# A change to a kernel

A Trainium2 kernel in raw Bass. Each change is traced through the code before it is run; then its result is given, and at the end why.

## The inputs

From the reference program:

~~~python
kernel_name = 'mk_gnn_preln_d4_gnn_r32_c58b31'
~~~

The reference program's inputs, by name, type and shape:

~~~text
x: float32 [50000, 128]
src: int32 [25000]
dst: int32 [25000]
edge_type_9: int32 [25000]
L0_gnn_W_msg: float32 [128, 128]
L0_gnn_b_msg: float32 [128]
L0_gnn_edge_embed: float32 [9, 128]
L0_gnn_W_ih: float32 [384, 128]
L0_gnn_W_hh: float32 [384, 128]
L0_gnn_b_ih: float32 [384]
L0_gnn_b_hh: float32 [384]
L1_gnn_W: float32 [128, 128]
L1_gnn_virtual_node: float32 [1, 128]
L2_gnn_coeffs_t: float32 [3]
L2_gnn_lin_weight: float32 [3, 128, 128]
L2_gnn_lin_bias: float32 [3, 128]
L2_gnn_att_src: float32 [3, 1, 4, 32]
L2_gnn_att_dst: float32 [3, 1, 4, 32]
L3_gnn_W1_l: float32 [128, 128]
L3_gnn_b1: float32 [128]
L3_gnn_W1_r: float32 [128, 128]
L3_gnn_W2_l: float32 [128, 128]
L3_gnn_b2: float32 [128]
L3_gnn_W2_r: float32 [128, 128]
~~~

## The kernel

This version passes the check below. Parts that the changes do not touch are left out, as marked.

~~~python
import concourse.bass as bass
from concourse import mybir
from concourse.alu_op_type import AluOpType as ALU
from contextlib import ExitStack
F32 = mybir.dt.float32
I32 = mybir.dt.int32
BF16 = mybir.dt.bfloat16
ACT = mybir.ActivationFunctionType
AX_X = mybir.AxisListType.X
P = 128
D = 128
NODES = 50000
# ... lines 13 to 16 left out
GROUP = 4
# ... lines 18 to 36 left out
def held(eng, reg, value):
    if isinstance(value, int):
        return value
    eng.reg_add(reg, value, 0)
    return eng.snap(reg)
def due(value):
    return not isinstance(value, int) or value > 0
# ... lines 44 to 228 left out
def edge_pass(nc, K, tag, table, sums, width, norm, node_stream=None, mean=False, into=False):
# ... lines 230 to 232 left out
    with ExitStack() as st:
# ... lines 234 to 265 left out
        if node_stream == "colsum":
            nr = c.sb(n("node_rn"), [P, PER, GROUP * 2]); nh = c.sb(n("node_h"), [P, PER, GROUP * D])
# ... lines 268 to 274 left out
        if stream:
            @block.sync
            def _(sp):
                rows = rows_by_group(table, D)
                def load(i, m):
# ... lines 280 to 285 left out
                    sp.dma_start(nx[:, m, :], rows[:, bass.ds(q * (GROUP * D), GROUP * D)]).then_inc(s_nx[m], 16)
# ... lines 287 to 293 left out
        def _(pool):
            reg = pool.alloc_register(n("pool_count"))
# ... lines 296 to 298 left out
            def gather_index(i, half):
                a = half * HALF
                pool.tensor_copy(gi[:, a:a + HALF], K["src_idx"][:, bass.ds(i * RING + a, HALF)]).then_inc(s_gi, 1)
            def gather(i, k):
# ... lines 303 to 306 left out
                idx_count = held(pool, reg, i * 2 + k // HALF + 1)
                pool.wait_ge(s_start, 1)
                pool.wait_ge(s_gi, idx_count)
                if due(count):
                    count = held(pool, reg, count)
# ... lines 312 to 320 left out
            def body(i):
                last = isinstance(i, int) and i == STEPS - 1
                for k in range(RING):
                    if k % HALF == 0:
# ... lines 325 to 333 left out
                        pool.tensor_copy(si[:, k:k + HALF],
                                         idx[:, bass.ds(i * RING + k, HALF)]).then_inc(s_si, 1)
                    if not last:
                        gather(i + 1, k)
                    idx_count = held(pool, reg, i * 2 + k // HALF + 1)
# ... lines 339 to 342 left out
                    run_count = held(pool, reg, i * RING + k + 1)
# ... lines 344 to 347 left out
                    if into:
                        if k >= HALF or due(i):
                            turn = held(pool, reg, sc0 + (i * 16 + 16 if k >= HALF else i * 16))
# ... lines 351 to 367 left out
        def _(v):
            reg = v.alloc_register(n("vector_count"))
# ... lines 370 to 374 left out
            def node_group(i, m):
# ... lines 376 to 380 left out
                count = held(v, reg, q + 1)
# ... lines 382 to 387 left out
                v.tensor_copy(K["node_mv"][:, bass.ds(q * (2 * GROUP), 2 * GROUP)], nmv[:, m, :]).then_inc(s_nu, 1)
            def body(i):
                for half in (0, 1):
                    a = half * HALF
                    u = i * 2 + half
                    if norm:
# ... lines 394 to 397 left out
                        count = held(v, reg, u + 1)
# ... lines 399 to 411 left out
                    for k in range(a, a + HALF):
# ... lines 413 to 421 left out
                        same = K["same"][:, bass.ds(col, 1)]
# ... lines 423 to 425 left out
                        if onehot:
                            if due(col):
                                v.wait_ge(s_hot, col)
                            v.scalar_tensor_tensor(run[:, k, D:width], prev[:, D:width], same,
                                                   K["onehot"][:, bass.ds(col, 1), :].rearrange("p a t -> p (a t)"),
                                                   ALU.mult, ALU.add).then_inc(s_hot, 1)
                        if mean:
# ... lines 433 to 435 left out
                            v.tensor_scalar(res[:, k, :], run[:, k, :], K["inv_edge"][:, bass.ds(col, 1)], None,
                                            ALU.mult).then_inc(s_res, 1)
                        if node_stream == "colsum":
                            if due(col):
                                v.wait_ge(s_ac, col)
                            v.scalar_tensor_tensor(acc[:], h[:, k, :], K["valid"][:, bass.ds(col, 1)], acc[:],
# ... lines 442 to 460 left out
        if norm:
            @block.scalar
            def _(act):
                reg = act.alloc_register(n("act_count"))
                def node_group(i, m):
# ... lines 466 to 469 left out
                    act.copy(nr[:, m, :], K["node_rn"][:, bass.ds(q * (2 * GROUP), 2 * GROUP)]).then_inc(s_nr, 1)
# ... lines 471 to 526 left out
def finish_stats(nc, K, tag):
    with ExitStack() as st:
        c = Ctx(nc, st)
        sd = c.sb(f"{tag}_sd", [P, TILES])
        s_sd = c.sem(f"{tag}_sd_done"); s_v = c.sem(f"{tag}_rstd_done")
        block = c.phase()
        mv = K["node_mv"][:].rearrange("p (j t) -> p j t", t=2)
        rn = K["node_rn"][:].rearrange("p (j t) -> p j t", t=2)
        @block.scalar
        def _(act):
            act.activation(sd[:], mv[:, :, 1], ACT.Sqrt, bias=K["eps"][:, 0:1]).then_inc(s_sd, 1)
        @block.vector
        def _(v):
            v.wait_ge(s_sd, 1)
            v.reciprocal(rn[:, :, 0], sd[:]).then_inc(s_v, 1)
            v.wait_ge(s_v, 1)
            v.scalar_tensor_tensor(rn[:, :, 1], mv[:, :, 0], -1.0, rn[:, :, 0], ALU.mult, ALU.mult)
def gru_nodes(nc, K, x_in, x_out):
    with ExitStack() as st:
        c = Ctx(nc, st)
        x = c.sb("gru_x", [P, GROUP, GROUP * D]); ag = c.sb("gru_sum", [P, GROUP, GROUP, WIDE])
        rn = c.sb("gru_rn", [P, GROUP, 2 * GROUP])
        hn = c.sb("gru_hn", [P, 2, GROUP * D]); hT = c.sb("gru_hT", [P, 2, GROUP * D])
        aT = c.sb("gru_aT", [P, 2, GROUP * D]); cT = c.sb("gru_cT", [STACK, 2, GROUP * D], BF16)
        cb = c.sb("gru_counts", [P, 2, GROUP, STACK], BF16); ident_b = c.sb("gru_ident", [P, P], BF16)
        r = c.sb("gru_r", [P, 2, GROUP * D]); z = c.sb("gru_z", [P, 2, GROUP * D])
        t = c.sb("gru_t", [P, 2, GROUP * D]); u = c.sb("gru_u", [P, 2, GROUP * D])
        nn = c.sb("gru_n", [P, 2, GROUP * D]); d = c.sb("gru_d", [P, 2, GROUP * D])
        e = c.sb("gru_e", [P, 2, GROUP * D]); hw = c.sb("gru_new", [P, 2, GROUP * D])
        xo = c.sb("gru_xo", [P, GROUP, GROUP * D])
        bs = c.sb("gru_bn", [P, GROUP, GROUP, 6]); mv = c.sb("gru_mv", [P, GROUP, 2 * GROUP])
        pA, pB, pO, pR, pZ, pI, pH = (c.ps(f"gru_p{k}", [P, GROUP * D]) for k in "ABORZIH")
        pC = c.ps("gru_pC", [STACK, GROUP * D], BF16)
        s_x = [c.sem(f"gru_x_in{k}") for k in range(GROUP)]
        s_a = [c.sem(f"gru_sum_in{k}") for k in range(GROUP)]
        s_o = [c.sem(f"gru_out{k}") for k in range(GROUP)]
        s_rn = c.sem("gru_rn_done"); s_hn = c.sem("gru_hn_done"); s_ta = c.sem("gru_h_transposed")
        s_tb = c.sem("gru_sum_transposed"); s_tc = c.sem("gru_counts_transposed")
        s_hT = c.sem("gru_hT_done"); s_aT = c.sem("gru_aT_done"); s_cT = c.sem("gru_cT_done")
        s_hi = c.sem("gru_counts_high"); s_lo = c.sem("gru_counts_low")
        s_gr = c.sem("gru_gate_r"); s_gh = c.sem("gru_gate_h"); s_gi = c.sem("gru_gate_i"); s_gz = c.sem("gru_gate_z")
        s_r = c.sem("gru_r_done"); s_z = c.sem("gru_z_done"); s_t = c.sem("gru_t_done"); s_u = c.sem("gru_u_done")
        s_n = c.sem("gru_n_done"); s_d = c.sem("gru_d_done"); s_e = c.sem("gru_e_done"); s_h = c.sem("gru_new_done")
        s_to = c.sem("gru_new_transposed"); s_xo = c.sem("gru_xo_done"); s_bn = c.sem("gru_bn_done")
        s_mv = c.sem("gru_mv_done"); s_st = c.sem("gru_stats_done")
        s_k = c.sem("gru_const")
        zero = c.sb("gru_zero", [P, GROUP * D]); s_zero = c.sem("gru_zero_ready"); s_clr = c.sem("gru_cleared")
        block = c.phase()
        xr, ar, xw = rows_by_group(x_in, D), rows_by_group(K["ag_wide"], WIDE), rows_by_group(x_out, D)
        clear = rows_by_group(K["ag"], D)
        W = GROUP * D
        @block.sync
        def _(sp):
            def store(q, k):
                sp.wait_ge(s_xo, q + 1)
                sp.dma_start(xw[:, bass.ds(q * W, W)], xo[:, k, :]).then_inc(s_o[k], 16)
            def body(i):
                for k in range(GROUP):
                    q = i * GROUP + k
                    if due(q - GROUP + 1):
                        sp.wait_ge(s_xo, q - GROUP + 1)
                        sp.wait_ge(s_hn, q - GROUP + 1)
                    sp.dma_start(x[:, k, :], xr[:, bass.ds(q * W, W)]).then_inc(s_x[k], 16)
                    if due(q - GROUP + 1):
                        sp.wait_ge(s_tb, q - GROUP + 1)
                        sp.wait_ge(s_lo, q - GROUP + 1)
                    sp.dma_start(ag[:, k, :, :], ar[:, bass.ds(q * (GROUP * WIDE), GROUP * WIDE)]
                                 .rearrange("p (j w) -> p j w", w=WIDE)).then_inc(s_a[k], 16)
                    if not due(q):
                        sp.wait_ge(s_zero, 1)
                    sp.dma_start(clear[:, bass.ds(q * W, W)], zero[:]).then_inc(s_clr, 16)
                    if due(q - 2):
                        store(q - 3, (k - 3) % GROUP)
            looped(sp, body, GROUPS // GROUP)
            for q in range(GROUPS - 3, GROUPS):
                store(q, q % GROUP)
            for k in range(GROUP):
                sp.wait_ge(s_o[k], 16 * (GROUPS // GROUP))
            sp.wait_ge(s_clr, 16 * GROUPS)
        @block.gpsimd
# ... lines 607 to 616 stand in the diff
                if due(q - 1):
                    n3 = held(pool, reg, q - 1)
                    pool.wait_ge(s_k, 1)
                    pool.wait_ge(s_ta, n3)
                for j in range(GROUP):
                    ins = pool.tensor_scalar(hn[:, k % 2, j * D:(j + 1) * D], x[:, k, j * D:(j + 1) * D],
                                             rn[:, k, 2 * j:2 * j + 1], rn[:, k, 2 * j + 1:2 * j + 2],
                                             ALU.mult, ALU.add)
                ins.then_inc(s_hn, 1)
            def mix(q, b):
                pool.wait_ge(s_n, q + 1)
                pool.tensor_tensor(d[:, b, :], hT[:, b, :], nn[:, b, :], ALU.subtract).then_inc(s_d, 1)
                pool.wait_ge(s_d, q + 1)
                pool.wait_ge(s_z, q + 1)
                if due(q - 1):
                    pool.wait_ge(s_h, q - 1)
                pool.tensor_tensor(e[:, b, :], d[:, b, :], z[:, b, :], ALU.mult).then_inc(s_e, 1)
            def body(i):
                for k in range(GROUP):
                    q = i * GROUP + k
                    normalise(i, q, k)
                    if due(q - 1):
                        mix(q - 2, k % 2)
            looped(pool, body, GROUPS // GROUP)
            mix(GROUPS - 2, 0)
            mix(GROUPS - 1, 1)
        @block.scalar
        def _(act):
            def gates(q, b):
                act.wait_ge(s_gr, q + 1)
                act.activation(r[:, b, :], pR[:], ACT.Sigmoid, bias=K["b_rz"][:, 0:1]).then_inc(s_r, 1)
                act.wait_ge(s_u, q + 1)
                if due(q - 1):
                    act.wait_ge(s_h, q - 1)
                act.activation(nn[:, b, :], u[:, b, :], ACT.Tanh, bias=K["b_n"][:, 0:1]).then_inc(s_n, 1)
                act.wait_ge(s_gz, q + 1)
                if due(q - 1):
                    act.wait_ge(s_e, q - 1)
                act.activation(z[:, b, :], pZ[:], ACT.Sigmoid, bias=K["b_rz"][:, 1:2]).then_inc(s_z, 1)
            def copies(q, b):
                act.wait_ge(s_tb, q + 1)
                if due(q - 1):
                    act.wait_ge(s_gz, q - 1)
                act.activation(aT[:, b, :], pB[:], ACT.Identity).then_inc(s_aT, 1)
                act.wait_ge(s_ta, q + 1)
                if due(q - 1):
                    act.wait_ge(s_d, q - 1)
                act.activation(hT[:, b, :], pA[:], ACT.Relu).then_inc(s_hT, 1)
            def body(i):
                for k in range(GROUP):
                    q = i * GROUP + k
                    copies(q, k % 2)
                    if due(q):
                        gates(q - 1, (k - 1) % 2)
            looped(act, body, GROUPS // GROUP)
            gates(GROUPS - 1, 1)
        @block.vector
        def _(v):
            reg = v.alloc_register("gru_vector")
            v.tensor_copy(ident_b[:], K["ident"][:]).then_inc(s_k, 1)
            v.memset(zero[:], 0.0).then_inc(s_zero, 1)
            def split(i, q, k):
                counts = ag[:, k, :, D:WIDE].unsqueeze(2).to_broadcast([P, GROUP, SPLIT, SLOTS])
                high, low = (cb[:, k % 2, :, a:a + STACK // 2].rearrange("p j (n t) -> p j n t", t=SLOTS)
                             for a in (0, STACK // 2))
                v.wait_ge(s_a[k], i * 16 + 16)
                if due(q - 1):
                    v.wait_ge(s_tc, q - 1)
                v.tensor_copy(high, counts).then_inc(s_hi, 1)
                v.wait_ge(s_hi, q + 1)
                v.tensor_tensor(low, counts, high, ALU.subtract).then_inc(s_lo, 1)
            def new(q, b):
                v.wait_ge(s_e, q + 1)
                if due(q - 1):
                    v.wait_ge(s_to, q - 1)
                v.tensor_tensor(hw[:, b, :], e[:, b, :], nn[:, b, :], ALU.add).then_inc(s_h, 1)
            def copy_counts(q, b):
                v.wait_ge(s_tc, q + 1)
                if due(q - 1):
                    v.wait_ge(s_gz, q - 1)
# ... lines 697 to 711 left out
            def stats(q, k):
# ... lines 713 to 716 left out
                count = held(v, reg, q + 1)
                v.wait_ge(s_k, 1)
# ... lines 719 to 723 left out
                v.tensor_copy(K["node_mv"][:, bass.ds(q * (2 * GROUP), 2 * GROUP)], mv[:, k, :]).then_inc(s_st, 1)
# ... lines 725 to 747 left out
        def _(pe):
# ... lines 749 to 766 left out
                    pe.wait_ge(s_xo, q)
                for j in range(GROUP):
                    ins = pe.transpose(pO[:, j * D:(j + 1) * D], hw[:, b, j * D:(j + 1) * D], ident[:])
                ins.then_inc(s_to, 1)
            def gates(q, b, more=True):
                pe.wait_ge(s_aT, q + 1)
                pe.wait_ge(s_cT, q + 1)
                pe.wait_ge(s_hT, q + 1)
                for p, g, parts, done, free in ((pR, 0, "hic", s_gr, s_r), (pH, 2, "h", s_gh, s_t),
                                                (pI, 2, "ic", s_gi, s_u), (pZ, 1, "hic", s_gz, s_z)):
                    if due(q):
                        pe.wait_ge(free, q)
                    for part in parts:
                        w, rhs = {"h": (K["w_hh"], hT), "i": (K["w_in"], aT), "c": (K["emb_in"], cT)}[part]
                        ins = pe.matmul(p[:], w[:, g * D:(g + 1) * D], rhs[:, b, :],
                                        start=(part == parts[0]), stop=(part == parts[-1]))
                    ins.then_inc(done, 1)
                    if p is pR and more:
                        turn_counts(q + 1, 1 - b)
                    if p is pH and due(q):
                        back(q - 1, 1 - b)
            def turn_rows(q, b):
                pe.wait_ge(s_hn, q + 1)
                if due(q):
                    pe.wait_ge(s_hT, q)
                for j in range(GROUP):
                    ins = pe.transpose(pA[:, j * D:(j + 1) * D], hn[:, b, j * D:(j + 1) * D], ident[:])
                ins.then_inc(s_ta, 1)
            def body(i):
                for k in range(GROUP):
                    q = i * GROUP + k
                    turn_sums(i, q, k)
                    turn_rows(q, k % 2)
                    if due(q):
                        gates(q - 1, (k - 1) % 2)
                    else:
                        turn_counts(q, k % 2)
            looped(pe, body, GROUPS // GROUP)
            gates(GROUPS - 1, 1, more=False)
            back(GROUPS - 1, 1)
def gin_nodes(nc, K, x_in, x_out):
    with ExitStack() as st:
        c = Ctx(nc, st)
        W = GROUP * D
        x = c.sb("gin_x", [P, GROUP, W]); ag = c.sb("gin_sum", [P, GROUP, W])
        rn = c.sb("gin_rn", [P, GROUP, 2 * GROUP]); hn = c.sb("gin_hn", [P, 2, W]); tr = c.sb("gin_t", [P, 2, W])
        tT = c.sb("gin_tT", [P, 2, W]); xo = c.sb("gin_xo", [P, GROUP, W])
        bs = c.sb("gin_bn", [P, 2, GROUP, 6]); mv = c.sb("gin_mv", [P, 2, GROUP, 2])
        sd = c.sb("gin_sd", [P, 2, GROUP]); rs = c.sb("gin_rs", [P, 2, GROUP]); nm = c.sb("gin_nm", [P, 2, GROUP])
        h2 = c.sb("gin_h2", [P, 2, W]); h2T = c.sb("gin_h2T", [P, 2, W])
        xt = c.sb("gin_xt", [P, GROUP, GROUP, XT_W]); ad = c.sb("gin_ad", [P, GROUP, GROUP, HEADS])
        pA = [c.ps(f"gin_pA{b}", [P, W]) for b in range(2)]; pB = [c.ps(f"gin_pB{b}", [P, W]) for b in range(2)]
        pC = [c.ps(f"gin_pC{b}", [P, W]) for b in range(2)]; pD = [c.ps(f"gin_pD{b}", [P, 2, XT_W]) for b in range(2)]
        s_x = [c.sem(f"gin_x_in{k}") for k in range(GROUP)]; s_a = [c.sem(f"gin_sum_in{k}") for k in range(GROUP)]
        s_o = [c.sem(f"gin_x_out{k}") for k in range(GROUP)]; s_xs = [c.sem(f"gin_xt_out{k}") for k in range(GROUP)]
        s_as = [c.sem(f"gin_ad_out{k}") for k in range(GROUP)]
        s_k = c.sem("gin_const"); s_rn = c.sem("gin_rn_done"); s_hn = c.sem("gin_hn_done"); s_tr = c.sem("gin_t_done")
        s_ta = c.sem("gin_t_turned"); s_tT = c.sem("gin_tT_done"); s_mb = c.sem("gin_product"); s_xo = c.sem("gin_xo_done")
        s_bn = c.sem("gin_bn_done"); s_mv = c.sem("gin_mv_done"); s_sd = c.sem("gin_sd_done"); s_rs = c.sem("gin_rs_done")
        s_nm = c.sem("gin_nm_done"); s_h2 = c.sem("gin_h2_done"); s_tc = c.sem("gin_h2_turned")
        s_h2T = c.sem("gin_h2T_done"); s_md = c.sem("gin_xt_product"); s_xt = c.sem("gin_xt_done"); s_ad = c.sem("gin_ad_done")
        block = c.phase()
        xr, ar, xw = rows_by_group(x_in, D), rows_by_group(K["ag"], D), rows_by_group(x_out, D)
        xtw, adw = rows_by_group(K["xt"], XT_W), rows_by_group(K["ad"], HEADS)
        N = GROUPS // GROUP
        @block.sync
        def _(sp):
            def body(i):
                for k in range(GROUP):
                    q = i * GROUP + k
                    if due(q - GROUP + 1):
                        sp.wait_ge(s_xo, q - GROUP + 1)
                    sp.dma_start(x[:, k, :], xr[:, bass.ds(q * W, W)]).then_inc(s_x[k], 16)
                    sp.dma_start(ag[:, k, :], ar[:, bass.ds(q * W, W)]).then_inc(s_a[k], 16)
            looped(sp, body, N)
            for k in range(GROUP):
                sp.wait_ge(s_o[k], 16 * N)
                sp.wait_ge(s_xs[k], 16 * N)
                sp.wait_ge(s_as[k], 16 * N)
        @block.gpsimd
# ... lines 847 to 856 stand in the diff
                if due(q - 1):
                    n3 = held(pool, reg, q - 1)
                    pool.wait_ge(s_k, 1)
                    pool.wait_ge(s_tr, n3)
                for j in range(GROUP):
                    ins = pool.tensor_scalar(hn[:, k % 2, j * D:(j + 1) * D], x[:, k, j * D:(j + 1) * D],
                                             rn[:, k, 2 * j:2 * j + 1], rn[:, k, 2 * j + 1:2 * j + 2],
                                             ALU.mult, ALU.add)
                ins.then_inc(s_hn, 1)
            def normalise_new(q, k):
                b = k % 2
                n1 = held(pool, reg, q + 1)
                pool.wait_ge(s_k, 1)
                pool.wait_ge(s_nm, n1)
                if due(q - 1):
                    n2 = held(pool, reg, q - 1)
                    pool.wait_ge(s_k, 1)
                    pool.wait_ge(s_tc, n2)
                for j in range(GROUP):
                    ins = pool.tensor_scalar(h2[:, b, j * D:(j + 1) * D], xo[:, k, j * D:(j + 1) * D],
                                             rs[:, b, j:j + 1], nm[:, b, j:j + 1], ALU.mult, ALU.add)
                ins.then_inc(s_h2, 1)
            def body(i):
                for k in range(GROUP):
                    q = i * GROUP + k
                    normalise(i, q, k)
                    if due(q - 1):
                        normalise_new(q - 2, (k - 2) % GROUP)
            looped(pool, body, N)
            normalise_new(GROUPS - 2, GROUP - 2)
            normalise_new(GROUPS - 1, GROUP - 1)
        @block.scalar
        def _(act):
            def turned(q, b):
                act.wait_ge(s_ta, q + 1)
                act.activation(tT[:, b, :], pA[b][:], ACT.Identity, bias=K["v_col"][:, 0:1]).then_inc(s_tT, 1)
            def deviation(q, b):
                act.wait_ge(s_mv, q + 1)
                if due(q - 1):
                    act.wait_ge(s_rs, q - 1)
                act.activation(sd[:, b, :], mv[:, b, :, 1], ACT.Sqrt, bias=K["eps"][:, 0:1]).then_inc(s_sd, 1)
            def turned_new(q, b):
                act.wait_ge(s_tc, q + 1)
                act.activation(h2T[:, b, :], pC[b][:], ACT.Relu).then_inc(s_h2T, 1)
            def rows(q, k, stored):
                act.wait_ge(s_md, q + 1)
                if due(stored):
                    act.wait_ge(s_xs[k], stored)
                    act.wait_ge(s_as[k], stored)
                act.activation(xt[:, k, 0:2, :], pD[0][:], ACT.Identity)
                act.activation(xt[:, k, 2:4, :], pD[1][:], ACT.Identity).then_inc(s_xt, 1)
                act.wait_ge(s_xt, q + 1)
                act.copy(ad[:, k, :, :], xt[:, k, :, D + HEADS:XT_W]).then_inc(s_ad, 1)
            def store_x(q, k):
                act.wait_ge(s_xo, q + 1)
                act.dma_start(xw[:, bass.ds(q * W, W)], xo[:, k, :]).then_inc(s_o[k], 16)
            def store_xt(q, k):
                act.wait_ge(s_ad, q + 1)
                act.dma_start(xtw[:, bass.ds(q * (GROUP * XT_W), GROUP * XT_W)].rearrange("p (j w) -> p j w", w=XT_W),
                             xt[:, k, :, :]).then_inc(s_xs[k], 16)
                act.dma_start(adw[:, bass.ds(q * (GROUP * HEADS), GROUP * HEADS)].rearrange("p (j w) -> p j w", w=HEADS),
                             ad[:, k, :, :]).then_inc(s_as[k], 16)
            def body(i):
                for k in range(GROUP):
                    q = i * GROUP + k
                    turned(q, k % 2)
                    if due(q):
                        deviation(q - 1, (k - 1) % 2)
                    if due(q - 2):
                        turned_new(q - 3, (k - 3) % 2)
                    if due(q - 3):
                        rows(q - 4, k, (i - 1) * 16)
                    if due(q - 1):
                        store_x(q - 2, (k - 2) % GROUP)
                    if due(q - 4):
                        store_xt(q - 5, (k - 5) % GROUP)
            looped(act, body, N, peel=2)
            deviation(GROUPS - 1, 1)
            rows(GROUPS - 4, 0, (N - 1) * 16)
            store_xt(GROUPS - 5, GROUP - 1)
# ... lines 937 to 944 left out
        def _(v):
            reg = v.alloc_register("gin_vector")
            v.memset(sd[:], 1.0).then_inc(s_k, 1)
            def add_sums(i, q, k):
                v.wait_ge(s_hn, q + 1)
# ... lines 950 to 960 left out
            def stats(q, k):
# ... lines 962 to 968 left out
                count = held(v, reg, q + 1)
                v.wait_ge(s_k, 1)
# ... lines 971 to 1044 left out
def gat_gather(nc, K, G):
    at = earlier(K, gathered=16 * STEPS, scattered=16 * STEPS)
    g0, sc0 = at["gathered"], at["scattered"]
    with ExitStack() as st:
# ... lines 1049 to 1056 left out
        def _(pool):
            reg = pool.alloc_register("gat_pool")
            pool.memset(a[:], 0.0).then_inc(s_start, 1)
            pool.wait_ge(s_start, 1)
            def body(i):
                for k in range(RING):
                    if k % HALF == 0:
# ... lines 1064 to 1068 left out
                        pool.tensor_copy(gi[:, k:k + HALF], K["src_idx"][:, bass.ds(i * RING + k, HALF)]).then_inc(s_gi, 1)
                        pool.tensor_copy(di[:, k:k + HALF], K["dst_row"][:, bass.ds(i * RING + k, HALF)]).then_inc(s_di, 1)
                    n = held(pool, reg, i * 2 + k // HALF + 1)
# ... lines 1072 to 1074 left out
                    if due(i):
                        n = held(pool, reg, i * RING - RING + k + 1)
# ... lines 1077 to 1085 left out
        def _(act):
            def body(i):
                for k in range(RING):
                    act.wait_ge(s_start, 1)
                    act.wait_ge(s_g[k], g0 + i * 16 + 16)
                    act.copy(G["rows"][:, bass.ds(i * RING + k, 1), :].rearrange("p a w -> p (a w)"),
# ... lines 1092 to 1094 left out
        def _(v):
            def body(i):
                for k in range(RING):
                    v.wait_ge(s_g[k], g0 + i * 16 + 16)
                    v.wait_ge(s_a[k], sc0 + i * 16 + 16)
                    v.tensor_tensor(G["alpha"][:, bass.ds(i * RING + k, 1), :].rearrange("p a w -> p (a w)"),
# ... lines 1101 to 1137 left out
def gat_sum(nc, K, G, x):
    at = earlier(K, scattered=16 * STEPS, fix_written=16)
    sc0 = at["scattered"]
    with ExitStack() as st:
# ... lines 1142 to 1163 left out
        def _(pool):
            reg = pool.alloc_register("gsum_pool")
            def body(i):
                for k in range(RING):
                    if k % HALF == 0:
# ... lines 1169 to 1172 left out
                        pool.tensor_copy(si[:, k:k + HALF],
                                         K["add_idx_whole"][:, bass.ds(i * RING + k, HALF)]).then_inc(s_si, 1)
                    count = held(pool, reg, i * 2 + k // HALF + 1)
                    pool.wait_ge(s_clear, 2)
                    pool.wait_ge(s_si, count)
                    count = held(pool, reg, i * RING + k + 1)
                    pool.wait_ge(s_clear, 2)
                    pool.wait_ge(s_res, count)
                    if k >= HALF or due(i):
                        turn = held(pool, reg, sc0 + (i * 16 + 16 if k >= HALF else i * 16))
# ... lines 1183 to 1199 left out
        def _(v):
# ... lines 1201 to 1203 left out
            def body(i):
                if due(i):
                    v.wait_ge(s_run, i * RING)
                rows = G["rows"][:, bass.ds(i * RING, RING), 0:D].rearrange("p c (h e) -> p c h e", h=HEADS)
                w = G["weight"][:, bass.ds(i * RING, RING), :].unsqueeze(3).to_broadcast([P, RING, HEADS, HD])
                v.tensor_tensor(wr[:].rearrange("p c (h e) -> p c h e", h=HEADS), rows, w, ALU.mult).then_inc(s_w, 1)
                v.wait_ge(s_w, i + 1)
                for k in range(RING):
                    col = i * RING + k
                    rescale = G["rescale"][:, bass.ds(col, 1), :].rearrange("p a h -> p (a h)")
                    rden = G["alpha"][:, bass.ds(col, 1), :].rearrange("p a h -> p (a h)")
# ... lines 1215 to 1218 left out
                    if due(col):
                        v.wait_ge(s_hd, col)
                        v.scalar_tensor_tensor(hd[:], run[:, (k - 1) % RING, :], K["head_end"][:, bass.ds(col - 1, 1)],
# ... lines 1222 to 1239 left out
            step(v.tensor_reduce(mt[:], cm[:], AX_X, ALU.max))
            step(v.tensor_tensor(mt[:], mt[:], G["head_top"][:], ALU.max))
            v.tensor_copy(mb[:], mt[:].unsqueeze(2).to_broadcast([P, HEADS, P])).then_inc(s_mb, 1)
            step(v.tensor_tensor(hs[:], G["head_top"][:], mt[:], ALU.subtract))
            v.wait_ge(s_pm, 1)
            for h in range(HEADS):
                ins = v.tensor_scalar(dd[:, h, :], pm[:, h, :], G["tail_top"][:, h:h + 1], 0.0, ALU.subtract, ALU.max)
            ins.then_inc(s_dd, 1)
            v.wait_ge(s_ex, 2)
            v.tensor_tensor(ge[:], ge[:], K["carry_qp"][:].unsqueeze(1).to_broadcast([P, HEADS, P]), ALU.mult).then_inc(s_ge, 1)
            step(v.tensor_tensor(heads(num[:, 0:D]), heads(hd[:]), spread(hs[:]), ALU.mult))
            step(v.tensor_tensor(num[:, D:D + HEADS], G["head_den"][:], hs[:], ALU.mult))
            v.wait_ge(s_pc, 1)
            step(v.tensor_tensor(num[:], num[:], pc[:], ALU.add))
            step(v.tensor_scalar(rd[:], num[:, D:D + HEADS], 1e-16, None, ALU.add))
            step(v.reciprocal(rd[:], rd[:]))
            v.tensor_tensor(heads(fixed[:]), heads(num[:, 0:D]), spread(rd[:]), ALU.mult).then_inc(s_fd, 1)
        @block.tensor
        def _(pe):
            pe.wait_ge(s_tb, 1)
            for h in range(HEADS):
                ins = pe.transpose(pt[:, h, :], tb[:, h, :], K["ident"][:])
            ins.then_inc(s_pt, 1)
            pe.wait_ge(s_mb, 1)
            for h in range(HEADS):
                ins = pe.transpose(pm[:, h, :], mb[:, h, :], K["ident"][:])
            ins.then_inc(s_pm, 1)
            pe.wait_ge(s_ge, 1)
            for h in range(HEADS):
                pe.matmul(pc[:, h * HD:(h + 1) * HD], ge[:, h, :], run[:, RING - 1, h * HD:(h + 1) * HD],
                          start=True, stop=True)
                ins = pe.matmul(pc[:, D + h:D + h + 1], ge[:, h, :], G["tail_den"][:, h:h + 1],
                                start=True, stop=True)
            ins.then_inc(s_pc, 1)
def sage_first(nc, K, x_in, u_out, y_out):
    with ExitStack() as st:
        c = Ctx(nc, st)
        W = GROUP * D
        x = c.sb("s1_x", [P, GROUP, W]); ag = c.sb("s1_sum", [P, GROUP, W]); rn = c.sb("s1_rn", [P, GROUP, 2 * GROUP])
        hn = c.sb("s1_hn", [P, 2, W]); hT = c.sb("s1_hT", [P, 2, W])
        aT = c.sb("s1_aT", [P, 2, W]); hA = c.sb("s1_h1", [P, 2, W]); xb = c.sb("s1_xb", [P, GROUP, W])
        uo = c.sb("s1_u", [P, GROUP, W]); yo = c.sb("s1_y", [P, GROUP, W])
        pA = c.ps("s1_pA", [P, W]); pB = c.ps("s1_pB", [P, W]); pC = c.ps("s1_pC", [P, W])
        pU = [c.ps(f"s1_pU{b}", [P, W]) for b in range(2)]; pY = [c.ps(f"s1_pY{b}", [P, W]) for b in range(2)]
        s_x = [c.sem(f"s1_x_in{k}") for k in range(GROUP)]; s_a = [c.sem(f"s1_sum_in{k}") for k in range(GROUP)]
        s_uo = [c.sem(f"s1_u_out{k}") for k in range(GROUP)]; s_yo = [c.sem(f"s1_y_out{k}") for k in range(GROUP)]
        s_k = c.sem("s1_const"); s_rn = c.sem("s1_rn_done"); s_hn = c.sem("s1_hn_done"); s_xb = c.sem("s1_xb_done")
        s_ta = c.sem("s1_h_turned"); s_tb = c.sem("s1_mean_turned"); s_hT = c.sem("s1_hT_done")
        s_aT = c.sem("s1_aT_done"); s_mc = c.sem("s1_product"); s_hA = c.sem("s1_h1_done"); s_md = c.sem("s1_product2")
        s_u = c.sem("s1_u_done"); s_y = c.sem("s1_y_done")
        block = c.phase()
        xr, ar = rows_by_group(x_in, D), rows_by_group(K["ag"], D)
        uw, yw = rows_by_group(u_out, D), rows_by_group(y_out, D)
        N = GROUPS // GROUP
        @block.sync
        def _(sp):
            def store(q, k):
                sp.wait_ge(s_u, q + 1)
                sp.dma_start(uw[:, bass.ds(q * W, W)], uo[:, k, :]).then_inc(s_uo[k], 16)
                sp.wait_ge(s_y, q + 1)
                sp.dma_start(yw[:, bass.ds(q * W, W)], yo[:, k, :]).then_inc(s_yo[k], 16)
            def body(i):
                for k in range(GROUP):
                    q = i * GROUP + k
                    if due(q - GROUP + 1):
                        sp.wait_ge(s_xb, q - GROUP + 1)
                        sp.wait_ge(s_tb, q - GROUP + 1)
                    sp.dma_start(x[:, k, :], xr[:, bass.ds(q * W, W)]).then_inc(s_x[k], 16)
                    sp.dma_start(ag[:, k, :], ar[:, bass.ds(q * W, W)]).then_inc(s_a[k], 16)
                    if due(q - 2):
                        store(q - 3, (k - 3) % GROUP)
            looped(sp, body, N)
            for q in range(GROUPS - 3, GROUPS):
                store(q, q % GROUP)
            for k in range(GROUP):
                sp.wait_ge(s_uo[k], 16 * N)
                sp.wait_ge(s_yo[k], 16 * N)
        @block.gpsimd
        def _(pool):
            reg = pool.alloc_register("s1_pool")
# ... lines 1320 to 1329 stand in the diff
                    if due(q - 1):
                        n3 = held(pool, reg, q - 1)
                        pool.wait_ge(s_k, 1)
                        pool.wait_ge(s_ta, n3)
                    for j in range(GROUP):
                        ins = pool.tensor_scalar(hn[:, k % 2, j * D:(j + 1) * D], x[:, k, j * D:(j + 1) * D],
                                                 rn[:, k, 2 * j:2 * j + 1], rn[:, k, 2 * j + 1:2 * j + 2],
                                                 ALU.mult, ALU.add)
                    ins.then_inc(s_hn, 1)
                    if due(q - GROUP + 1):
                        pool.wait_ge(s_y, q - GROUP + 1)
                    pool.tensor_tensor(xb[:, k, :].rearrange("p (j d) -> p j d", d=D),
                                       x[:, k, :].rearrange("p (j d) -> p j d", d=D),
                                       K["b2_bc"][:].unsqueeze(1).to_broadcast([P, GROUP, D]), ALU.add).then_inc(s_xb, 1)
            looped(pool, body, N)
        @block.scalar
        def _(act):
            def body(i):
                for k in range(GROUP):
                    q = i * GROUP + k
                    act.wait_ge(s_ta, q + 1)
                    act.activation(hT[:, k % 2, :], pA[:], ACT.Relu).then_inc(s_hT, 1)
                    if due(q):
                        copy_u(q - 1, (k - 1) % GROUP, (i if k >= 1 else i - 1) * 16)
                    act.wait_ge(s_mc, q + 1)
                    act.activation(hA[:, k % 2, :], pC[:], ACT.Relu, bias=K["b1"][:, 0:1]).then_inc(s_hA, 1)
            def copy_u(q, k, stored):
                act.wait_ge(s_md, q + 1)
                if due(stored):
                    act.wait_ge(s_uo[k], stored)
                act.activation(uo[:, k, :], pU[k % 2][:], ACT.Identity).then_inc(s_u, 1)
            looped(act, body, N, peel=2)
            copy_u(GROUPS - 1, GROUP - 1, (N - 1) * 16)
        @block.vector
        def _(v):
            v.memset(aT[:], 0.0).then_inc(s_k, 1)
            v.wait_ge(s_k, 1)
            def add(q, k, stored):
                v.wait_ge(s_md, q + 1)
                v.wait_ge(s_xb, q + 1)
                if due(stored):
                    v.wait_ge(s_yo[k], stored)
                v.tensor_tensor(yo[:, k, :], pY[k % 2][:], xb[:, k, :], ALU.add).then_inc(s_y, 1)
            def body(i):
                for k in range(GROUP):
                    q = i * GROUP + k
                    v.wait_ge(s_tb, q + 1)
                    v.tensor_copy(aT[:, k % 2, :], pB[:]).then_inc(s_aT, 1)
                    if due(q):
                        add(q - 1, (k - 1) % GROUP, (i if k >= 1 else i - 1) * 16)
            looped(v, body, N, peel=2)
            add(GROUPS - 1, GROUP - 1, (N - 1) * 16)
        @block.tensor
        def _(pe):
            def second(q, k):
                pe.wait_ge(s_hA, q + 1)
                if due(q - 1):
                    pe.wait_ge(s_u, q - 1)
                    pe.wait_ge(s_y, q - 1)
                for bank, w in ((pU, 0), (pY, D)):
                    for j in range(GROUP):
                        ins = pe.matmul(bank[k % 2][:, j * D:(j + 1) * D], hA[:, k % 2, j * D:(j + 1) * D],
                                        K["w2lr"][:, w:w + D], start=True, stop=True)
                ins.then_inc(s_md, 1)
            def body(i):
                for k in range(GROUP):
                    q = i * GROUP + k
                    b = k % 2
                    pe.wait_ge(s_hn, q + 1)
                    if due(q):
                        pe.wait_ge(s_hT, q)
                    for j in range(GROUP):
                        ins = pe.transpose(pA[:, j * D:(j + 1) * D], hn[:, b, j * D:(j + 1) * D], K["ident"][:])
                    ins.then_inc(s_ta, 1)
                    pe.wait_ge(s_a[k], i * 16 + 16)
                    if due(q):
                        pe.wait_ge(s_aT, q)
                    for j in range(GROUP):
                        ins = pe.transpose(pB[:, j * D:(j + 1) * D], ag[:, k, j * D:(j + 1) * D], K["ident"][:])
                    ins.then_inc(s_tb, 1)
# ... lines 1410 to 1417 left out
def program(nc, A, out):
    with ExitStack() as st:
        c = Ctx(nc, st)
        K = {"counts": dict(gathered=0, scattered=0, fix_rows=0, fix_written=0)}
        for name, shape in (("ident", [P, P]), ("ones", [P, 1]), ("eps", [P, 1]), ("real", [P, 1]), ("valid", [P, COLS]),
                            ("same", [P, COLS]), ("carry_qp", [P, P]), ("carry_pq", [P, P]),
                            ("node_mv", [P, 2 * TILES]), ("node_rn", [P, 2 * TILES]), ("inv_edge", [P, COLS]), ("inv_head", [P, 1]),
# ... lines 1425 to 1515 left out
~~~

## The check

Each version is built for the chip and then run in the instruction-level simulator with its race detector on. The run must end, and the outputs must be finite and agree with the reference within bounds. A version can fail by a data race, a semaphore race, a deadlock, NaN or inf, wrong values, a read of memory that it has not written, or a refusal by the build. The simulator fills memory that was never written with NaN and refuses most reads of bytes that still belong to an earlier tile.

## Change 1, to the kernel above

~~~diff
--- before.py
+++ after.py
@@ -607,10 +607,16 @@
         def _(pool):
             reg = pool.alloc_register("gru_pool")
             def normalise(i, q, k):
-                pool.tensor_copy(rn[:, k, :], K["node_rn"][:, bass.ds(q * (2 * GROUP), 2 * GROUP)]).then_inc(s_rn, 1)
-                n1 = held(pool, reg, q + 1)
-                pool.wait_ge(s_k, 1)
-                pool.wait_ge(s_rn, n1)
+                if k == 0:
+                    if due(i):
+                        n0 = held(pool, reg, i * GROUP)
+                        pool.wait_ge(s_k, 1)
+                        pool.wait_ge(s_hn, n0)
+                    pool.tensor_copy(rn[:].rearrange("p k c -> p (k c)"),
+                                     K["node_rn"][:, bass.ds(i * (2 * GROUP * GROUP), 2 * GROUP * GROUP)]).then_inc(s_rn, 1)
+                    n1 = held(pool, reg, i + 1)
+                    pool.wait_ge(s_k, 1)
+                    pool.wait_ge(s_rn, n1)
                 n2 = held(pool, reg, i * 16 + 16)
                 pool.wait_ge(s_k, 1)
                 pool.wait_ge(s_x[k], n2)
@@ -847,10 +853,16 @@
         def _(pool):
             reg = pool.alloc_register("gin_pool")
             def normalise(i, q, k):
-                pool.tensor_copy(rn[:, k, :], K["node_rn"][:, bass.ds(q * (2 * GROUP), 2 * GROUP)]).then_inc(s_rn, 1)
-                n1 = held(pool, reg, q + 1)
-                pool.wait_ge(s_k, 1)
-                pool.wait_ge(s_rn, n1)
+                if k == 0:
+                    if due(i):
+                        n0 = held(pool, reg, i * GROUP)
+                        pool.wait_ge(s_k, 1)
+                        pool.wait_ge(s_hn, n0)
+                    pool.tensor_copy(rn[:].rearrange("p k c -> p (k c)"),
+                                     K["node_rn"][:, bass.ds(i * (2 * GROUP * GROUP), 2 * GROUP * GROUP)]).then_inc(s_rn, 1)
+                    n1 = held(pool, reg, i + 1)
+                    pool.wait_ge(s_k, 1)
+                    pool.wait_ge(s_rn, n1)
                 n2 = held(pool, reg, i * 16 + 16)
                 pool.wait_ge(s_k, 1)
                 pool.wait_ge(s_x[k], n2)
@@ -1320,10 +1332,16 @@
             def body(i):
                 for k in range(GROUP):
                     q = i * GROUP + k
-                    pool.tensor_copy(rn[:, k, :], K["node_rn"][:, bass.ds(q * (2 * GROUP), 2 * GROUP)]).then_inc(s_rn, 1)
-                    n1 = held(pool, reg, q + 1)
-                    pool.wait_ge(s_k, 1)
-                    pool.wait_ge(s_rn, n1)
+                    if k == 0:
+                        if due(i):
+                            n0 = held(pool, reg, i * GROUP)
+                            pool.wait_ge(s_k, 1)
+                            pool.wait_ge(s_hn, n0)
+                        pool.tensor_copy(rn[:].rearrange("p k c -> p (k c)"),
+                                         K["node_rn"][:, bass.ds(i * (2 * GROUP * GROUP), 2 * GROUP * GROUP)]).then_inc(s_rn, 1)
+                        n1 = held(pool, reg, i + 1)
+                        pool.wait_ge(s_k, 1)
+                        pool.wait_ge(s_rn, n1)
                     n2 = held(pool, reg, i * 16 + 16)
                     pool.wait_ge(s_k, 1)
                     pool.wait_ge(s_x[k], n2)
~~~

### Trace

**Step 1. The hunks.**
- Hunk 1, `gru_nodes`, Pool `normalise`: four 8-column copies into `rn[:, k, :]` become one 32-column copy over all of `rn`, taken at `k == 0`. It adds a wait on `s_hn` at `i * GROUP`, and `s_rn` now counts trips (`i + 1`), not groups (`q + 1`).
- Hunk 2, `gin_nodes`, Pool `normalise`: the same edit on `gin_rn`, with that phase's `s_rn`, `s_hn` and `s_k`.
- Hunk 3, `sage_first`, Pool body: the same edit on `s1_rn`, inline in the `k` loop.

**Step 2. Shapes and the source index.** Each `rn` is `[P, GROUP, 2 * GROUP]`, which is [128, 4, 8]. `rearrange("p k c -> p (k c)")` gives [128, 32], with slot k at columns 8k to 8k+7. The source is `bass.ds(i * 32, 32)`.
- Old slot k of trip i took columns `q * 8` = 32i + 8k to 32i + 8k + 7. New slot k takes the same ones.
- Trip 0 reads 0..31, with slot 3 at 24..31. Trip 12 reads 384..415, and group 50 (k = 2) gets 400..407, as 50 * 8 requires.
- Is the last trip in bounds? The constant for `TILES` is left out. The tails (`mix(GROUPS - 1, 1)`, `normalise_new(GROUPS - 1, GROUP - 1)`) and the counts `16 * (GROUPS // GROUP)` fit only a `GROUPS` divisible by 4. The last trip is i = GROUPS/4 - 1, so the read ends at 32 * GROUPS/4 = 8 * GROUPS. The old last read, at q = GROUPS - 1, ended at 8 * GROUPS too. The bound has not moved.

**Step 3. Who writes the source?** `finish_stats` fills `rn[:, :, 0]` and `rn[:, :, 1]` of `K["node_rn"]` over every tile, in a phase of its own. The new copy reads slots 1 to 3 earlier than before, so could a writer inside these three phases be overtaken? The printed writers there target `K["node_mv"]` (the `stats` copy in gru), a different tensor. No printed line of the three phases writes `node_rn`, so reading columns up to three groups early sees the same bytes.

**Step 4. Read after write on `rn`.** The Trainium skill's GPSIMD engine reference says that consecutive Pool instructions are no barrier between cores, and that completion gates only what waits on the semaphore. The copy increments `s_rn` by 1, and Pool then waits for `i + 1`.
- Trip 0: one increment, wait 1. Trip 1: the second increment, wait 2. Trip 12: wait 13. The last trip waits N.
- The k = 1, 2, 3 reads of `rn[:, k, 2*j:2*j+1]` have no `s_rn` wait of their own. They follow the k = 0 wait in Pool's program, and that wait is met only after the whole 32-column copy has completed. Their slots are covered.

**Step 5. Write after read on `rn`.** This is the new danger. Formerly trip i overwrote slot 0 four groups after its last reader. Now slot 3, read by group 4i - 1, is overwritten at group 4i with nothing but possibly a `mix` or `xb` operation between. Does a line hold the copy? `n0 = held(pool, reg, i * GROUP)` and `pool.wait_ge(s_hn, n0)`.
- Trip 1: `s_hn` must reach 4. Its increments are one per group, on the fourth `tensor_scalar`. Groups 0..3 give 4, and the fourth comes from group 3's last read of slot 3.
- Trip 12: wait 48, from group 47. Last trip with N trips: wait 4N - 4, from the last group of trip N - 2.
- The increment rides only on the j = 3 instruction. Do j = 0..2 of group 4i - 1 also count as finished? The skill's tensor page describes GPSIMD as per-Q7 strict FIFO. Each core serves its own 16 partitions for both the reads and the copy, and the j = 3 completion needs all eight cores. Each core has therefore finished its earlier shares by then.
- The older slots 0..2 come earlier in the same queue and are covered by the same count.

**Step 6. Can the new wait block for ever?** It waits on Pool's own earlier work, so every needed increment must be issued before it.
- gru, trip 1: `normalise` for q = 0..3 has been issued, along with `mix(0)` and `mix(1)`, before q = 4. All four increments of `s_hn` precede the wait.
- Do those instructions depend on group 4? Group 3's normalise needs `s_x[3] >= 16` and `s_ta >= 2`. The load of x for q = 3 is not held by `due(q - GROUP + 1)` = due(0). `s_ta` 2 comes from `turn_rows(1)`, which needs `s_hn` 2. Nothing refers forward.
- gin: group 3's normalise needs `s_tr >= 2`, fed by `add_sums` behind `s_hn >= q + 1`. The part left out cannot be read, but group 3's requirement is the same as before and does not involve group 4.
- sage: group 3 needs `s_ta >= 2`, from PE after `s_hn >= 2` and `s_hT >= 1`, all earlier groups.
- Pool merely waits at the trip edge.

**Step 7. Removed waits.** The per-group wait `s_rn >= q + 1` is gone for k = 1..3, and with it a `s_k` wait. Does another consumer need `s_rn` at group counts? In sage, every printed consumer is in Pool; in gru and gin, no printed line outside `normalise` waits on `s_rn` or reads the local `rn`. Some gru, gin and sage lines are left out and cannot be checked. The `s_k` wait survives before `s_x[k]` at `pool.wait_ge(s_k, 1)` after `n2`.

**Step 8. The register and the semaphores.** One register serves n0, n1, n2 and n3. In trip 1, `held` puts 4 in it and the `s_hn` wait uses it. Only after that does `held` put in 2 for `s_rn`, then 32 for `s_x[0]`. No value is used after a rewrite, and `snap` is taken each time. `due(i)` is false for the integer 0 and true for a symbolic i. Could a symbolic i be 0? `looped` is left out, but a wait for 0 would pass anyway.

`s_hn` and `s_rn` are each incremented by Pool alone in the printed lines, in queue order. `s_hn` has one increment per group and no clear within its block, so no other increment can meet the value 4i. `s_k` gets its single increment from Vector's first instruction in each phase (`tensor_copy` to `ident_b`, `memset` of `sd`, `memset` of `aT`), so waiting for it at trip 1 is safe.

**Step 9. Operand legality and neighbours.** The copy is SBUF to SBUF on GpSimd, fp32, dense, with 128 partitions in dim 0 and one later dim of 32. The rearrangement merges contiguous dims of one tile. No size grows. In sage the instruction in front of the copy is the `xb` `tensor_tensor` of group 4i - 1, which does not touch `rn`. In gin `normalise_new` reads `rs` and `nm`, and in gru `mix` touches `d`, `e`, `hT`, `nn` and `z`.

**Step 10. Weighing.** No fault is found in any of the three hunks. The riskiest access is the 32-column overwrite of slot 3 directly behind group 4i - 1's reads. It is closed by `pool.wait_ge(s_hn, n0)` with n0 = 4i, and the reads that follow are closed by `pool.wait_ge(s_rn, n1)` with n1 = i + 1. What remains is a left-out line using the old `s_rn` count. The version is expected to pass.

Verdict before the run: it passes the check (chance of passing: 94 in 100).

### Result

The version passed the check.

## Why change 1 passed

A near version failed with a data race:

~~~text
RaceCondition: Single-core race (core 0)
WRITE(gin_rn) without proper synchronization with prior op READ(gin_rn) which is Pool instruction #1550, but this WRITE is only synchronized with Pool instructions through #1545.
Prior Instruction I-5739 :  PL TensorScalarPtr wait:S[gin_t_done]>=2 out=[dt.float32@gin_hn_set+512:[[1024, 128], [1, 128]]] in=[dt.float32@gin_x_set+1536:[[2048, 128], [1, 128]], dt.float32@gin_rn_set+24:[[32, 128], [1, 1]], dt.float32@gin_rn_set+25:[[32, 128], [1, 1]]] op0=AluOpType.mult reverse0=False op1=AluOpType.add reverse1=False apply_transpose=False is_tensor_scalar_addr=False is_scalar_tensor_tensor=False is_tensor_tensor_scan=False negate_second_output=False 
[cut]
~~~

From that version to this one:

~~~diff
--- before.py
+++ after.py
@@ -609,4 +609,8 @@
             def normalise(i, q, k):
                 if k == 0:
+                    if due(i):
+                        n0 = held(pool, reg, i * GROUP)
+                        pool.wait_ge(s_k, 1)
+                        pool.wait_ge(s_hn, n0)
                     pool.tensor_copy(rn[:].rearrange("p k c -> p (k c)"),
                                      K["node_rn"][:, bass.ds(i * (2 * GROUP * GROUP), 2 * GROUP * GROUP)]).then_inc(s_rn, 1)
@@ -851,4 +855,8 @@
             def normalise(i, q, k):
                 if k == 0:
+                    if due(i):
+                        n0 = held(pool, reg, i * GROUP)
+                        pool.wait_ge(s_k, 1)
+                        pool.wait_ge(s_hn, n0)
                     pool.tensor_copy(rn[:].rearrange("p k c -> p (k c)"),
                                      K["node_rn"][:, bass.ds(i * (2 * GROUP * GROUP), 2 * GROUP * GROUP)]).then_inc(s_rn, 1)
@@ -1326,4 +1334,8 @@
                     q = i * GROUP + k
                     if k == 0:
+                        if due(i):
+                            n0 = held(pool, reg, i * GROUP)
+                            pool.wait_ge(s_k, 1)
+                            pool.wait_ge(s_hn, n0)
                         pool.tensor_copy(rn[:].rearrange("p k c -> p (k c)"),
                                          K["node_rn"][:, bass.ds(i * (2 * GROUP * GROUP), 2 * GROUP * GROUP)]).then_inc(s_rn, 1)
~~~

The riskiest place is the one wide copy into `rn`. At trip i it overwrites slot 3, which group 4i - 1 has just read, whereas the old copy rewrote each slot four groups after its last reader. What keeps it right in gin and sage is `pool.wait_ge(s_hn, n0)` with `n0 = held(pool, reg, i * GROUP)`. `s_hn` rises once per group, on the last `tensor_scalar`, so at trip 1 the value 4 arrives only with group 3's last read of slot 3.

The near version lacks just that guard. Its message names a write of `gin_rn` against the read by Pool instruction #1550, at `gin_rn_set+24` and `+25`. Offset 24 is 8 * 3, so this is slot 3, j = 0. That read also waits for `gin_t_done` at 2, which is q - 1 with q = 3, so the write is likely the wide copy of trip 1. It was ordered with Pool only through #1545.

The rule comes from the message: queue order on Pool does not order a write after an earlier read, and a wait or an explicit drain must cover it. In the earlier passing kernel the distance of four groups, with waits on later results such as `s_tr` at q - 1, covered the old reads. The same gap in sage was not run to a message.

On a chip. No chip run of this version is shown, and a pass in the simulator leaves that open.

The trace in hindsight. Step 5 decided it, finding the slot 3 overwrite and the `s_hn` wait at 4i. Its side argument that earlier j reads are finished, by per-core order, was not what was tested; the near run shows only that Pool's queue order alone was not accepted, while the wait on j = 3 was accepted as covering j = 0..2.

Step 3 says "No printed line of the three phases writes `node_rn`", which holds for printed lines. Steps 2, 6, 7 and 8 leaned on left-out lines: `TILES`, `GROUPS`, `add_sums`, `looped` and other possible users of `s_rn`. The pass settles these doubts for the simulator. Step 5 is inexact where it puts "nothing but possibly a `mix` or `xb` operation" before the overwrite: in gin `normalise_new` stands there, as Step 9 says, and the verdict does not depend on it.

To carry over. When several per-slot Pool copies are merged into one wide copy, check the last slot's most recent reader and require a wait that covers that reader's completion, or an explicit drain, before the overwrite, even when both are Pool instructions.
